# A change to a kernel

A Trainium2 kernel in raw Bass. Each change is traced through the code before it is run; then its result is given, and at the end why.

## The inputs

From the reference program:

~~~python
kernel_name = 'mk_gnn_preln_d2_gnn_r32_82bd08'
~~~

The reference program's inputs, by name, type and shape:

~~~text
x: float32 [50000, 128]
src: int32 [50000]
dst: int32 [50000]
edge_attr_64: float32 [50000, 64]
edge_weight: float32 [50000]
node_vec: float32 [50000]
L0_gnn_W0: float32 [128, 128]
L0_gnn_b0: float32 [128]
L0_gnn_W1: float32 [128, 128]
L0_gnn_b1: float32 [128]
L0_gnn_W2: float32 [128, 128]
L0_gnn_b2: float32 [128]
L0_gnn_g0: float32 [128]
L0_gnn_be0: float32 [128]
L0_gnn_g1: float32 [128]
L0_gnn_be1: float32 [128]
L1_gnn_Wt: float32 [1, 64]
L1_gnn_bt: float32 [64]
L1_gnn_Wq1: float32 [128, 128]
L1_gnn_bq1: float32 [128]
L1_gnn_Wk1: float32 [128, 128]
L1_gnn_bk1: float32 [128]
L1_gnn_Wv1: float32 [128, 128]
L1_gnn_bv1: float32 [128]
L1_gnn_We1: float32 [128, 128]
L1_gnn_Wskip1: float32 [128, 128]
L1_gnn_bskip1: float32 [128]
L1_gnn_Wq2: float32 [128, 128]
L1_gnn_bq2: float32 [128]
L1_gnn_Wk2: float32 [128, 128]
L1_gnn_bk2: float32 [128]
L1_gnn_Wv2: float32 [128, 128]
L1_gnn_bv2: float32 [128]
L1_gnn_We2: float32 [128, 128]
L1_gnn_Wskip2: float32 [128, 128]
L1_gnn_bskip2: float32 [128]
~~~

## The kernel

This version passes the check below. Parts that the changes do not touch are left out, as marked.

~~~python
import math
from contextlib import ExitStack
import concourse.bass as bass
from concourse import mybir
F32 = mybir.dt.float32
I32 = mybir.dt.int32
U32 = mybir.dt.uint32
ALU = mybir.AluOpType
ACT = mybir.ActivationFunctionType
AX = mybir.AxisListType
P = 128
NJ = 8
EG = 7
HALF = NJ // 2
BANK = 512
# ... lines 16 to 23 left out
class Steps:
    def __init__(self, sem, per_group):
        self.sem, self.per_group = sem, per_group
    def start(self, g):
        self.g, self.k = g, 0
    def mark(self, ins):
        ins.then_inc(self.sem, 1)
        self.k += 1
    def wait(self, eng):
        eng.wait_ge(self.sem, self.g * self.per_group + self.k)
    def end(self):
        assert self.k == self.per_group, (self.k, self.per_group)
class State:
    pass
def fresh_semaphores(nc, st, names, primed=None, gpsimd_dma=()):
# ... lines 39 to 41 left out
    for name, credit in (primed or {}).items():
        nc.gpsimd.sem_inc(sems[name], credit)
    nc.all_engine_barrier()
    for name in gpsimd_dma:
        sems[name] = st.ctx.enter_context(nc.semaphore(f"{name}_{st.phase}"))
    return sems
def setup_phase(nc, st, a):
    N, E, EC, NR = st.N, st.E, st.EC, st.NR
    full = E // EC
    rest = E - full * EC
    s = fresh_semaphores(nc, st, ["fill", "load", "load2", "zero", "step", "diag", "bc", "diag2", "tri", "msgpad"])
    with ExitStack() as ctx:
        sb = lambda n, sh, d=F32: ctx.enter_context(nc.sbuf_tensor(n, sh, d))
# ... lines 55 to 62 left out
        block = ctx.enter_context(nc.Block())
        n_w = 0
        @block.gpsimd
        def _(pool):
            nc.gpsimd.memset(zeros[:, :], 0.0).then_inc(s["fill"], 1)
            nc.gpsimd.memset(st.src_i[:, :], 0).then_inc(s["fill"], 1)
            nc.gpsimd.memset(dst_i[:, :], NO_NODE).then_inc(s["fill"], 1)
            nc.gpsimd.memset(next_i[:, :], NO_NODE + 1).then_inc(s["fill"], 1)
            nc.gpsimd.memset(st.ew[:, :], 0.0).then_inc(s["fill"], 1)
            nc.gpsimd.memset(st.nv[:, :], 0.0).then_inc(s["fill"], 1)
            nc.gpsimd.memset(st.ident[:, :], 0.0).then_inc(s["fill"], 1)
            nc.gpsimd.memset(st.tri[:, :], 1.0).then_inc(s["fill"], 1)
            nc.gpsimd.memset(st.ones[:, :], 1.0).then_inc(s["fill"], 1)
            nc.gpsimd.memset(st.eps[:, :], EPS).then_inc(s["fill"], 1)
            nc.gpsimd.memset(st.half_pi[:, :], math.pi / 2).then_inc(s["fill"], 1)
            pool.wait_ge(s["fill"], 11)
            nc.gpsimd.affine_select(out=st.ident[:, :], in_=st.ident[:, :], compare_op=ALU.not_equal, fill=1.0,
                                    base=0, pattern=[[-1, P]], channel_multiplier=1).then_inc(s["tri"], 1)
            nc.gpsimd.affine_select(out=st.tri[:, :], in_=st.tri[:, :], compare_op=ALU.is_gt, fill=0.0,
                                    base=0, pattern=[[1, P]], channel_multiplier=-1).then_inc(s["tri"], 1)
        @block.sync
        def _(sp):
            nonlocal n_w
            plain = [(st.w[0], a["L0_gnn_W0"]), (st.w[1], a["L0_gnn_W1"]), (st.w[2], a["L0_gnn_W2"])]
            for c in range(2):
                for j, name in enumerate(("Wk", "Wv", "Wq", "Wskip")):
                    plain.append((st.w4[:, c, j * P:(j + 1) * P], a[f"L1_gnn_{name}{c + 1}"]))
                    bias = a[f"L1_gnn_b{name[1:]}{c + 1}"]
                    plain.append((st.b4[:, c, j * P:(j + 1) * P],
                                  bias.rearrange("(o n) -> o n", o=1).broadcast_to([P, P])))
                plain.append((st.we[:, c * P:(c + 1) * P], a[f"L1_gnn_We{c + 1}"]))
            for layer in range(3):
                plain.append((st.b0[:, layer, :],
                              a[f"L0_gnn_b{layer}"].rearrange("(o n) -> o n", o=1).broadcast_to([P, P])))
            for j, name in enumerate(("g0", "be0", "g1", "be1")):
                plain.append((st.gb[:, j:j + 1], a[f"L0_gnn_{name}"].rearrange("(n o) -> n o", o=1)))
            TD = st.TD
            plain.append((st.wt[:, :], a["L1_gnn_Wt"].broadcast_to([P, TD])))
            plain.append((st.bt[:, :], a["L1_gnn_bt"].rearrange("(o n) -> o n", o=1).broadcast_to([P, TD])))
            for dst, src in plain:
                sp.dma_start(dst if isinstance(dst, bass.AP) else dst[:, :], src).then_inc(s["load"], 16)
# ... lines 104 to 111 left out
            with nc.allow_non_contiguous_dma(reason="one element per partition"):
# ... lines 113 to 115 left out
            G, tail = st.NGROUPS - 1, st.TAILP
            nvv = st.nv[:, :].rearrange("p (g j) -> p g j", j=NJ)
            sp.dma_start(nvv[:, 0:G, :],
                         a["node_vec"][0:G * P * NJ].rearrange("(g p j) -> p g j", p=P, j=NJ)
                         ).then_inc(s["load2"], 16)
            sp.dma_start(nvv[0:tail, G, :],
                         a["node_vec"][G * P * NJ:N].rearrange("(p j) -> p j", j=NJ)).then_inc(s["load2"], 16)
            sp.wait_ge(s["load"], 16 * n_w)
            sp.wait_ge(s["load2"], 16 * 9)
        @block.scalar
        def _(act):
            act.dma_start(st.msg[0:E, :].rearrange("(p r) d -> p (r d)", p=16),
                          a["edge_attr_64"].rearrange("(p r) d -> p (r d)", p=16),
                          max_dma_last_dim=32768).then_inc(s["msgpad"], 16)
            act.wait_ge(s["fill"], 11)
            pad = (P * EC - E) * st.MD // 16
            act.dma_start(st.msg[E:P * EC, :].rearrange("(p r) d -> p (r d)", p=16),
                          zeros[0:16, 0:pad]).then_inc(s["msgpad"], 16)
            n = 0
            for table, width in ((st.agg0, W0COLS), (st.agg, P)):
                view = table.rearrange("(p r) d -> p (r d)", p=P)
                piece = EC * width // 8
                for k in range(8):
                    act.dma_start(view[:, k * piece:(k + 1) * piece], zeros[:, 0:piece]).then_inc(s["zero"], 16)
                    n += 1
            act.wait_ge(s["zero"], 16 * n)
            act.wait_ge(s["msgpad"], 32)
        @block.vector
        def _(dve):
            chain = Steps(s["step"], 99)
            chain.start(0)
            def link(ins):
                chain.mark(ins)
                chain.wait(dve)
# ... lines 150 to 155 left out
            link(nc.vector.tensor_scalar(st.contn[:, 0:EC - 1], st.cont[:, 1:EC], 1.0, None, ALU.mult))
            link(nc.vector.tensor_tensor(lastf[:, 0:EC - 1], st.dstf[:, 0:EC - 1], st.dstf[:, 1:EC], ALU.not_equal))
            link(nc.vector.tensor_tensor(lastf[:, EC - 1:EC], st.dstf[:, EC - 1:EC], nextf[:, :], ALU.not_equal))
            link(nc.vector.tensor_scalar(tmp[:, :], lastf[:, :], -float(NO_NODE), float(NO_NODE),
                                         ALU.mult, ALU.add))
            link(nc.vector.tensor_tensor(tmp[:, :], tmp[:, :], st.dstf[:, :], ALU.add))
            link(nc.vector.tensor_copy(st.sidx_i[:, :], tmp[:, :]))
            link(nc.vector.tensor_scalar(tmp[:, :], st.dstf[:, :], float(N - 1), None, ALU.min))
            link(nc.vector.tensor_copy(st.qidx_i[:, :], tmp[:, :]))
            link(nc.vector.tensor_scalar(st.pen[:, :], st.cont[:, :], BIG, -BIG, ALU.mult, ALU.add))
            link(nc.vector.tensor_scalar(st.penn[:, :], st.contn[:, :], BIG, -BIG, ALU.mult, ALU.add))
            first, last = st.dstf[:, 0:1], st.dstf[:, EC - 1:EC]
            link(nc.vector.tensor_scalar(st.in_first[:, :], st.dstf[:, :], first, None, ALU.is_equal))
            link(nc.vector.tensor_scalar(st.in_last[:, :], st.dstf[:, :], last, None, ALU.is_equal))
            link(nc.vector.tensor_tensor(ends[:, 0:1], first, last, ALU.not_equal))
            link(nc.vector.tensor_scalar(st.two_ended[:, :], ends[:, 0:1], 1.0, None, ALU.mult))
            link(nc.vector.tensor_tensor(ends[:, 1:2], ends[:, 0:1], lastf[:, EC - 1:EC], ALU.max))
            link(nc.vector.tensor_scalar(ends[:, 2:3], ends[:, 1:2], -float(NO_NODE), float(NO_NODE),
                                         ALU.mult, ALU.add))
            link(nc.vector.tensor_tensor(ends[:, 3:4], ends[:, 2:3], first, ALU.add))
            link(nc.vector.tensor_copy(st.carry_to[:, :], ends[:, 3:4]))
            link(nc.vector.tensor_copy(st.carry_from[:, :], first))
            dve.wait_ge(s["tri"], 2)
            link(nc.vector.tensor_scalar(diag[:, 0, :], st.ident[:, :], first, None, ALU.mult))
            chain.mark(nc.vector.tensor_scalar(diag[:, 1, :], st.ident[:, :], last, None, ALU.mult))
            dve.sem_inc(s["diag2"], 1)
            chain.wait(dve)
            nc.vector.memset(ends[:, 0:1], 0.0).then_inc(s["diag"], 1)
            dve.wait_ge(s["bc"], 1)
            for m, (row, col) in enumerate(((0, first), (1, first), (0, last), (1, last))):
                link(nc.vector.tensor_scalar(st.same[:, m, :], st.psA[:, 0, row * P:(row + 1) * P], col, None,
                                             ALU.is_equal))
            link(nc.vector.tensor_tensor(st.carry[:, :], st.same[:, 2, :], st.tri[:, :], ALU.mult))
            link(nc.vector.tensor_scalar(st.pen_same[:, :, :], st.same[:, :, :], BIG, -BIG, ALU.mult, ALU.add))
        @block.tensor
        def _(pe):
            pe.wait_ge(s["diag"], 1)
# ... lines 193 to 198 stand in the diff
    norm = kind in ("first", "deg", "sage")
    sage = kind in ("deg", "sage")
    has_z = kind != "first"
    nload = (agg is not None) + (add is not None) + (resid is not None)
    wide_n = wide is not None
    units = NJ if wide_n else NJ // HALF
# ... lines 205 to 214 stand in the diff
    z_stored = (s["z_stored0"], s["z_stored1"])
    acols = W0COLS if kind == "deg" else P
    ycols = W0COLS if kind == "deg" else P
    grouped = lambda t: t.rearrange("(g p j) d -> p g j d", p=P, j=NJ)
    with ExitStack() as ctx:
        sb = lambda n, sh, d=F32: ctx.enter_context(nc.sbuf_tensor(f"{n}_{st.phase}", sh, d))
        A = sb("A", [P, 2, NJ, acols]) if agg is not None else None
# ... lines 222 to 227 stand in the diff
        std = sb("std", [P, 2, NJ])
        rstd = sb("rstd", [P, 2, NJ])
        deg1 = sb("deg1", [P, 2, NJ])
        inv = sb("inv", [P, 2, NJ])
        hT = sb("hT", [P, 2, NJ * P]) if kind != "final" else None
        O = sb("O", [P, 2, NJ, ocols]) if kind != "final" else None
        psA, psB = st.psA, st.psB
        block = ctx.enter_context(nc.Block())
        def load(sp, g, slot, tail):
            for tile, table in ((A, agg), (Y, add), (X, resid)):
                if tile is None:
                    continue
                if table.shape[0] == N and tail:
                    src = table[G * P * NJ:N, :].rearrange("(p j) d -> p j d", j=NJ)
                    sp.dma_start(tile[0:st.TAILP, slot, :, :], src).then_inc(loaded[slot], 16)
                else:
                    src = grouped(table[0:G * P * NJ, :]) if table.shape[0] == N else grouped(table)
                    sp.dma_start(tile[:, slot:slot + 1, :, :].rearrange("p g j d -> p g (j d)"),
                                 src[:, bass.ds(g, 1), :, :].rearrange("p g j d -> p g (j d)")
                                 ).then_inc(loaded[slot], 16)
        def consumed(sp, g):
            if norm:
                sp.wait_ge(s["normed"], g * NJ + NJ + 2 * NJ)
            elif kind == "final":
                sp.wait_ge(s["z_out"], g + 1)
            else:
                sp.wait_ge(s["z_ready"], g + 3)
        def store(sp, g, slot, tail):
            if final is not None:
                sp.wait_ge(s["z_out"], g + 1)
                if final.shape[0] == N and tail:
                    sp.dma_start(final[G * P * NJ:N, :].rearrange("(p j) d -> p j d", j=NJ),
                                 Z[0:st.TAILP, slot, :, :]).then_inc(z_stored[slot], 16)
                else:
                    dst = grouped(final[0:G * P * NJ, :]) if final.shape[0] == N else grouped(final)
                    sp.dma_start(dst[:, bass.ds(g, 1), :, :].rearrange("p g j d -> p g (j d)"),
                                 Z[:, slot:slot + 1, :, :].rearrange("p g j d -> p g (j d)")
                                 ).then_inc(z_stored[slot], 16)
            if nst:
                sp.wait_ge(s["y_out"], (g + 1) * units + 4)
                if first_table:
                    sp.wait_ge(s["nv_put"], g + 1)
                for table, lo, hi in stores:
                    sp.dma_start(grouped(table)[:, bass.ds(g, 1), :, :].rearrange("p g j d -> p (g j) d"),
                                 O[:, slot, :, lo:hi]).then_inc(stored[slot], 16)
        def retire(sp, slot, i):
            if final is not None:
                sp.wait_ge(z_stored[slot], 16 * (i + 1))
                sp.sem_inc(s["z_free"], 1)
            if nst:
                sp.wait_ge(stored[slot], 16 * nst * (i + 1))
                sp.sem_inc(s["o_free"], 1)
        @block.sync
        def _(sp):
            def store_then_load(g, slot, tail=False):
                store(sp, g, slot, False)
                consumed(sp, g)
                load(sp, g + 2, slot, tail)
            load(sp, 0, 0, False)
            load(sp, 1, 1, False)
            store_then_load(0, 0)
            with sp.Fori(0, G // 2 - 2) as i:
                store_then_load(2 * i + 1, 1)
                retire(sp, 0, i)
                store_then_load(2 * i + 2, 0)
                retire(sp, 1, i)
            last = G // 2 - 2
            store_then_load(2 * last + 1, 1)
            retire(sp, 0, last)
            store_then_load(2 * last + 2, 0, tail=True)
            retire(sp, 1, last)
            store(sp, G - 1, 1, False)
            retire(sp, 0, last + 1)
# ... lines 301 to 353 stand in the diff
                    chain.wait(dve)
                    chain.mark(nc.vector.tensor_scalar(st.inv[:, bass.ds(g * NJ, NJ)], inv[:, slot, :], 1.0, None,
# ... lines 356 to 363 stand in the diff
                if resid is not None and kind != "first":
                    dve.wait_ge(loaded[slot], 16 * nload * (i + 1))
                    nc.vector.tensor_tensor(z, z, X[:, slot, :, :], ALU.add).then_inc(s["z_out"], 1)
                    dve.wait_ge(s["z_out"], g + 1)
                if norm:
                    for j in range(NJ):
                        chain.mark(nc.vector.bn_stats(bn[:, slot, j, :], Z[:, slot, j, :]))
                    chain.wait(dve)
                    dve.sem_inc(s["fence"], 1)
                    for j in range(NJ):
                        ins = nc.vector.bn_aggr(mv[:, slot, j, :], bn[:, slot, j, :])
                        if j < NJ - 1:
# ... lines 376 to 407 stand in the diff
                    out = hT[:, slot, half * BANK:(half + 1) * BANK]
                    src = psA[:, 2 * slot + half, :]
                    if kind == "conv":
                        ins = act.activation(out, src, ACT.Copy)
                    elif affine is None:
                        ins = act.activation(out, src, ACT.Relu)
                    else:
# ... lines 415 to 431 stand in the diff
                    pe.wait_ge(s["z_ready"], g + 3)
                pe.wait_ge(s["h_ready"], g * 2 + 2)
# ... lines 434 to 439 stand in the diff
                    pe.wait_ge(s["y_out"], g * units + u + 1)
                    if wide_n:
                        ins = nc.tensor.matmul(psB[:, u % 4, :], hT[:, slot, u * P:(u + 1) * P],
                                               st.w4[:, wide, :], start=True, stop=True)
                    else:
                        for j in range(HALF):
                            t = u * HALF + j
                            ins = nc.tensor.matmul(psB[:, 2 * slot + u, j * P:(j + 1) * P],
# ... lines 448 to 454 stand in the diff
            body(2 * i + slot, slot, i)
def segment_sum_phase(nc, st, table, cols, agg, embed=False, take_rel=False, weighted=None):
    EC, NG = st.EC, st.EC // EG
    TD, MD = st.TD, st.MD
    names = ["idx_copied", "sidx_copied", "fence", "summed", "rel", "start",
             "msg0", "msg1", "step", "ang", "tenc", "tposed", "eat", "e_done", "e_out", "e_st0", "e_st1",
             "v0", "v1", "weighted", "tail",
             "sums_free", "eb_free"]
    primed = dict(summed=2 * EG, sums_free=2, rel=2, weighted=2, tenc=2, ang=2, tposed=2 * EG,
                  eat=4, e_done=8, e_out=4, eb_free=2)
    s = fresh_semaphores(nc, st, names, primed, gpsimd_dma=("rows0", "rows1", "scat0", "scat1"))
    rows_in, scat = (s["rows0"], s["rows1"]), (s["scat0"], s["scat1"])
    msg_in, e_st, v_in = (s["msg0"], s["msg1"]), (s["e_st0"], s["e_st1"]), (s["v0"], s["v1"])
    with ExitStack() as ctx:
        sb = lambda n, sh, d=F32: ctx.enter_context(nc.sbuf_tensor(f"{n}_{st.phase}", sh, d))
        gidx = sb("gidx", [P, 2, EG], I32)
        sidx = sb("sidx", [P, 2, EG], I32)
        rows = sb("rows", [P, 2, EG, cols])
        sums = sb("sums", [P, 2, EG, cols])
        V = sb("V", [P, 2, EG, P]) if weighted else None
        if embed:
            EA = sb("EA", [P, 2, EG, TD + MD])
            ang = sb("ang", [P, 2, EG, TD])
            turn = sb("turn", [P, EG, TD])
            eaT = sb("eaT", [P, 2, EG * P])
            EB = sb("EB", [P, 2, EG, 2 * P])
        psA, psB = st.psA, st.psB
        block = ctx.enter_context(nc.Block())
        @block.gpsimd
        def _(pool):
            def gathers(g, slot):
                pool.wait_ge(s["summed"], EG * g + EG)
                if take_rel:
                    pool.wait_ge(s["rel"], g + 1)
                pool.sem_inc(s["fence"], 1)
                nc.gpsimd.tensor_copy(gidx[:, slot, :], st.src_i[:, bass.ds(g * EG, EG)]
                                      ).then_inc(s["idx_copied"], 1)
                pool.wait_ge(s["idx_copied"], g + 1)
                pool.sem_inc(s["fence"], 1)
                for j in range(EG):
                    nc.gpsimd.indirect_dma_start(rows[:, slot, j, :], None, table[:, :],
                                                 bass.IndirectOffsetOnAxis(gidx[:, slot, j:j + 1], 0)
                                                 ).then_inc(rows_in[slot], 16)
            def retire(slot, i):
                pool.wait_ge(scat[slot], 16 * EG * (i + 1))
                pool.sem_inc(s["sums_free"], 1)
            def scatters(g, slot, midway=None):
                nc.gpsimd.tensor_copy(sidx[:, slot, :], st.sidx_i[:, bass.ds(g * EG, EG)]
# ... lines 503 to 505 left out
                pool.sem_inc(s["fence"], 1)
                for j in range(EG):
                    if j == 3 and midway is not None:
                        retire(*midway)
                    nc.gpsimd.indirect_dma_start(agg[:, :], bass.IndirectOffsetOnAxis(sidx[:, slot, j:j + 1], 0),
                                                 sums[:, slot, j, :], None, bounds_check=st.NR - 1,
                                                 oob_is_err=False).then_inc(scat[slot], 16)
            if weighted:
                scatters(0, 0)
                with pool.Fori(0, NG // 2 - 1) as i:
# ... lines 516 to 518 left out
            else:
# ... lines 520 to 522 left out
                with pool.Fori(0, NG // 2 - 1) as i:
                    gathers(2 * i + 2, 0)
                    retire(0, i)
                    scatters(2 * i + 1, 1)
                    gathers(2 * i + 3, 1)
                    retire(1, i)
                    scatters(2 * i + 2, 0)
                retire(0, NG // 2 - 1)
                scatters(NG - 1, 1)
            retire(1, NG // 2 - 1)
        @block.vector
        def _(dve):
            nc.vector.memset(sums[:, 1, EG - 1, :], 0.0).then_inc(s["start"], 1)
            dve.wait_ge(s["start"], 1)
            chain = Steps(s["step"], 6)
            def body(g, slot, i):
                if weighted:
                    dve.wait_ge(v_in[slot], 16 * (i + 1))
                    att = st.alpha[:, :, bass.ds(g * EG, EG)].rearrange("p h t -> p t h")
                    nc.vector.tensor_tensor(rows[:, slot, :, :].rearrange("p t (h c) -> p t h c", h=HEADS),
                                            V[:, slot, :, :].rearrange("p t (h c) -> p t h c", h=HEADS),
                                            att.unsqueeze(3).broadcast_to([P, EG, HEADS, P // HEADS]),
                                            ALU.mult).then_inc(s["weighted"], 1)
# ... lines 546 to 549 left out
                for j in range(EG):
                    before = sums[:, slot, j - 1, :] if j else sums[:, 1 - slot, EG - 1, :]
                    dve.wait_ge(s["summed"], EG * g + j + 2 * EG)
                    nc.vector.scalar_tensor_tensor(
                        sums[:, slot, j, :], before, st.cont[:, bass.ds(g * EG + j, 1)], rows[:, slot, j, :],
                        ALU.mult, ALU.add).then_inc(s["summed"], 1)
                if take_rel:
                    nc.vector.tensor_tensor(st.rel[:, bass.ds(g * EG, EG)], rows[:, slot, :, P],
                                            st.ew[:, bass.ds(g * EG, EG)], ALU.subtract).then_inc(s["rel"], 1)
                if embed:
# ... lines 560 to 562 left out
                    chain.mark(nc.vector.tensor_tensor(
                        a, st.rel[:, bass.ds(g * EG, EG)].unsqueeze(2).broadcast_to([P, EG, TD]),
                        st.wt[:, :].unsqueeze(1).broadcast_to([P, EG, TD]), ALU.mult))
                    chain.wait(dve)
                    chain.mark(nc.vector.tensor_tensor(
                        a, a, st.bt[:, :].unsqueeze(1).broadcast_to([P, EG, TD]), ALU.add))
                    chain.wait(dve)
                    chain.mark(nc.vector.tensor_scalar(turn[:, :, :], a, 1.0 / (2 * math.pi), MAGIC,
                                                       ALU.mult, ALU.add))
                    chain.wait(dve)
                    chain.mark(nc.vector.tensor_scalar(turn[:, :, :], turn[:, :, :], MAGIC, None, ALU.subtract))
                    chain.wait(dve)
                    chain.mark(nc.vector.scalar_tensor_tensor(a, turn[:, :, :], -TWO_PI_HI, a, ALU.mult, ALU.add))
                    chain.wait(dve)
                    chain.mark(nc.vector.scalar_tensor_tensor(a, turn[:, :, :], -TWO_PI_LO, a, ALU.mult, ALU.add))
                    chain.wait(dve)
                    nc.vector.scalar_tensor_tensor(a, a, -1.0, a, ALU.mult, ALU.max).then_inc(s["ang"], 1)
                    chain.end()
            edge_groups(dve, NG, body)
            dve.wait_ge(s["summed"], EG * NG + 2 * EG)
            nc.vector.tensor_copy(st.tail[:, 0:cols], sums[:, 1, EG - 1, :]).then_inc(s["tail"], 1)
        if weighted:
            @block.sync
            def _(sp):
                def body(g, slot, i):
                    sp.wait_ge(s["weighted"], g + 1)
                    sp.dma_start(V[:, slot, :, :],
                                 st.vj[:, bass.ds(g * EG, EG), :]).then_inc(v_in[slot], 16)
                edge_groups(sp, NG, body)
# ... lines 592 to 594 left out
        def _(sp):
            def load(g, slot):
                sp.dma_start(EA[:, slot, :, TD:TD + MD],
                             st.msg.rearrange("(p t) d -> p t d", p=P)[:, bass.ds(g * EG, EG), :]
                             ).then_inc(msg_in[slot], 16)
            def store(g, slot):
                sp.wait_ge(s["e_out"], 4 * g + 4 + 4)
                for c in range(2):
                    sp.dma_start(st.e[c][:, bass.ds(g * EG, EG), :],
                                 EB[:, slot, :, c * P:(c + 1) * P]).then_inc(e_st[slot], 16)
            def load_next_then_store(g, slot):
                sp.wait_ge(s["tposed"], EG * g + EG + 2 * EG)
                load(g + 2, slot)
                store(g, slot)
            def retire(slot, i):
                sp.wait_ge(e_st[slot], 32 * (i + 1))
                sp.sem_inc(s["eb_free"], 1)
# ... lines 612 to 627 left out
        def _(act):
            def body(g, slot, i):
                act.wait_ge(s["ang"], g + 3)
                act.wait_ge(s["tposed"], EG * g + EG)
                act.activation(EA[:, slot, :, 0:TD], ang[:, slot, :, :], ACT.Sin, scale=-1.0,
                               bias=st.half_pi[:, 0:1]).then_inc(s["tenc"], 1)
                for half in range(2):
                    n = (4 if half == 0 else EG - 4) * P
                    act.wait_ge(s["tposed"], EG * g + (4 if half == 0 else EG) + 2 * EG)
                    act.wait_ge(s["e_done"], 4 * g + 4)
                    act.activation(eaT[:, slot, half * BANK:half * BANK + n], psA[:, 2 * slot + half, 0:n],
                                   ACT.Copy).then_inc(s["eat"], 1)
                for b in range(4):
# ... lines 641 to 643 left out
                    act.activation(EB[:, slot, 2 * b:2 * b + n, :],
                                   psB[:, b, 0:n * 2 * P].rearrange("p (t d) -> p t d", d=2 * P),
                                   ACT.Copy).then_inc(s["e_out"], 1)
            edge_groups(act, NG, body)
        @block.tensor
        def _(pe):
            def body(g, slot, i):
                pe.wait_ge(s["tenc"], g + 3)
                pe.wait_ge(msg_in[slot], 16 * (i + 1))
                pe.wait_ge(s["eat"], 2 * g + 2)
                for j in range(EG):
                    nc.tensor.transpose(psA[:, 2 * slot + j // 4, (j % 4) * P:(j % 4 + 1) * P],
                                        EA[:, slot, j, :], st.ident[:, :]).then_inc(s["tposed"], 1)
                for b in range(4):
                    if b in (0, 2):
                        pe.wait_ge(s["eat"], 2 * g + b // 2 + 1 + 4)
                    pe.wait_ge(s["e_out"], 4 * g + b + 1)
                    for j in range(2 * b, min(2 * b + 2, EG)):
                        ins = nc.tensor.matmul(psB[:, b, (j % 2) * 2 * P:(j % 2 + 1) * 2 * P],
                                               eaT[:, slot, j * P:(j + 1) * P], st.we[:, :],
                                               start=True, stop=True)
                    ins.then_inc(s["e_done"], 1)
            edge_groups(pe, NG, body)
def carry_phase(nc, st, agg, cols):
    s = fresh_semaphores(nc, st, ["c", "sum"], gpsimd_dma=("got", "put"))
    with ExitStack() as ctx:
        row = ctx.enter_context(nc.sbuf_tensor(f"row_{st.phase}", [P, cols], F32))
        block = ctx.enter_context(nc.Block())
        @block.tensor
        def _(pe):
            nc.tensor.matmul(st.psA[:, 0, 0:cols], st.carry[:, :], st.tail[:, 0:cols],
                             start=True, stop=True).then_inc(s["c"], 1)
        @block.gpsimd
        def _(pool):
            nc.gpsimd.indirect_dma_start(row[:, :], None, agg[:, :],
                                         bass.IndirectOffsetOnAxis(st.carry_from[:, 0:1], 0)
                                         ).then_inc(s["got"], 16)
            pool.wait_ge(s["sum"], 1)
            nc.gpsimd.indirect_dma_start(agg[:, :], bass.IndirectOffsetOnAxis(st.carry_to[:, 0:1], 0),
                                         row[:, :], None, bounds_check=st.NR - 1,
                                         oob_is_err=False).then_inc(s["put"], 16)
            pool.wait_ge(s["put"], 16)
        @block.vector
        def _(dve):
            dve.wait_ge(s["c"], 1)
            dve.wait_ge(s["got"], 16)
            nc.vector.tensor_tensor(row[:, :], row[:, :], st.psA[:, 0, 0:cols], ALU.add).then_inc(s["sum"], 1)
def score_phase(nc, st, conv):
    EC, NG = st.EC, st.EC // EG
# ... lines 693 to 697 left out
    with ExitStack() as ctx:
        sb = lambda n, sh, d=F32: ctx.enter_context(nc.sbuf_tensor(f"{n}_{st.phase}", sh, d))
# ... lines 700 to 705 left out
        block = ctx.enter_context(nc.Block())
        @block.gpsimd
        def _(pool):
            def body(g, slot, i):
                pool.wait_ge(s["scored"], g + 1)
                pool.sem_inc(s["fence"], 1)
                for side, index in ((0, st.src_i), (1, st.qidx_i)):
                    nc.gpsimd.tensor_copy(idx[:, slot, side, :], index[:, bass.ds(g * EG, EG)]
                                          ).then_inc(s["idx_copied"], 1)
                pool.wait_ge(s["idx_copied"], 2 * g + 2)
                pool.sem_inc(s["fence"], 1)
                for j in range(EG):
                    nc.gpsimd.indirect_dma_start(KV[:, slot, j, :], None, st.kv[:, :],
                                                 bass.IndirectOffsetOnAxis(idx[:, slot, 0, j:j + 1], 0)
                                                 ).then_inc(got[slot], 16)
                    nc.gpsimd.indirect_dma_start(Q[:, slot, j, :], None, st.q[:, :],
                                                 bass.IndirectOffsetOnAxis(idx[:, slot, 1, j:j + 1], 0)
                                                 ).then_inc(got[slot], 16)
            edge_groups(pool, NG, body)
        @block.sync
        def _(sp):
            def load(g, slot):
                sp.dma_start(Eb[:, slot, :, :], st.e[conv][:, bass.ds(g * EG, EG), :]).then_inc(e_in[slot], 16)
            def store(g, slot):
                sp.wait_ge(s["v_ready"], g + 3)
                sp.dma_start(st.vj[:, bass.ds(g * EG, EG), :], V[:, slot, :, :]).then_inc(v_st[slot], 16)
            def store_then_load(g, slot):
                store(g, slot)
                sp.wait_ge(s["scored"], g + 3)
                load(g + 2, slot)
            def retire(slot, i):
                sp.wait_ge(v_st[slot], 16 * (i + 1))
                sp.sem_inc(s["v_free"], 1)
# ... lines 739 to 754 left out
        def _(dve):
            chain = Steps(s["step"], 3)
            def body(g, slot, i):
# ... lines 758 to 765 left out
                chain.wait(dve)
                chain.mark(nc.vector.tensor_tensor(Q[:, slot, :, :], k, Q[:, slot, :, :], ALU.mult))
                chain.wait(dve)
# ... lines 769 to 771 left out
                chain.wait(dve)
                nc.vector.tensor_scalar(st.alpha[:, :, bass.ds(g * EG, EG)].rearrange("p h t -> p t h"),
                                        dots[:, slot, :].rearrange("p (t h) -> p t h", h=HEADS), scale, None,
                                        ALU.mult).then_inc(s["scored"], 1)
                chain.end()
            edge_groups(dve, NG, body)
def softmax_phase(nc, st):
    EC = st.EC
    s = fresh_semaphores(nc, st, ["step", "d", "m", "e", "x", "t", "u"])
    H = HEADS
    with ExitStack() as ctx:
        sb = lambda n, sh, d=F32: ctx.enter_context(nc.sbuf_tensor(f"{n}_{st.phase}", sh, d))
# ... lines 784 to 792 left out
        block = ctx.enter_context(nc.Block())
        inside = (st.in_first, st.in_last)
        @block.vector
        def _(dve):
            chain = Steps(s["step"], 999)
            chain.start(0)
            def link(ins):
                chain.mark(ins)
                chain.wait(dve)
# ... lines 802 to 858 left out
        def _(act):
            act.wait_ge(s["x"], 1)
            act.activation(st.alpha[:, :, :], st.alpha[:, :, :], ACT.Exp).then_inc(s["e"], 1)
        @block.tensor
        def _(pe):
            pe.wait_ge(s["d"], 1)
            for side in range(2):
                for h in range(H):
                    ins = nc.tensor.matmul(st.psA[:, side, h * P:(h + 1) * P], st.ones[:, :],
                                           diag[:, side * H + h, :], start=True, stop=True)
            ins.then_inc(s["m"], 1)
            pe.wait_ge(s["t"], 1)
            for side in range(2):
                for other in range(2):
                    mask = st.same[:, 2 * other + side, :]
                    ins = nc.tensor.matmul(st.psB[:, 0, side * H:(side + 1) * H], mask,
                                           part[:, other * H:(other + 1) * H],
                                           start=(other == 0), stop=(other == 1))
            ins.then_inc(s["u"], 1)
def build(nc, a, out):
    st = State()
    st.N, D = a["x"].shape
    st.E = a["src"].shape[0]
    st.MD = a["edge_attr_64"].shape[1]
    st.TD = a["L1_gnn_Wt"].shape[1]
    assert D == P and st.TD + st.MD == P
    st.NGROUPS = -(-st.N // (P * NJ))
    st.NR = st.NGROUPS * P * NJ
    st.TAILP = (st.N - (st.NGROUPS - 1) * P * NJ) // NJ
    st.EC = -(-st.E // (P * 2 * EG)) * 2 * EG
    assert st.TAILP * NJ == st.N - (st.NGROUPS - 1) * P * NJ and st.NGROUPS % 2 == 1
    assert st.E // st.EC == P - 1 and st.NR < NO_NODE and st.NR == P * st.EC
    EC, NR, N = st.EC, st.NR, st.N
    dram = lambda n, sh: nc.dram_tensor(n, sh, F32, kind="Internal").ap()
    st.msg = dram("msg_padded", [P * EC, st.MD])
    table0 = dram("table0", [NR, W0COLS])
    table1, table2 = dram("table1", [NR, P]), dram("table2", [NR, P])
    st.agg0, st.agg = dram("agg0", [NR, W0COLS]), dram("agg", [NR, P])
    x1 = dram("x1", [NR, P])
    st.kv, st.q, st.skip = dram("kv", [NR, 2 * P]), dram("q", [NR, P]), dram("skip", [NR, P])
    skip2 = dram("skip2", [NR, P])
    st.e = [dram(f"edge_emb{c}", [P, EC, P]) for c in range(2)]
    st.vj = dram("vj", [P, EC, P])
    with ExitStack() as ctx:
        sb = lambda n, sh, d=F32: ctx.enter_context(nc.sbuf_tensor(n, sh, d))
        st.src_i, st.sidx_i, st.qidx_i = sb("src_i", [P, EC], I32), sb("sidx_i", [P, EC], I32), sb("qidx_i", [P, EC], I32)
        st.dstf, st.ew, st.rel = sb("dstf", [P, EC]), sb("ew", [P, EC]), sb("rel", [P, EC])
        st.cont, st.contn, st.pen, st.penn = (sb(n, [P, EC]) for n in ("cont", "contn", "pen", "penn"))
        st.in_first, st.in_last = sb("in_first", [P, EC]), sb("in_last", [P, EC])
        st.nv, st.inv = sb("nv", [P, NR // P]), sb("inv_deg", [P, NR // P])
        st.alpha = sb("alpha", [P, HEADS, EC])
        st.ident, st.tri, st.ones = sb("ident", [P, P]), sb("tri", [P, P]), sb("ones", [P, P])
        st.carry = sb("carry", [P, P])
        st.same, st.pen_same = sb("same", [P, 4, P]), sb("pen_same", [P, 4, P])
        st.tail = sb("tail", [P, W0COLS])
        st.two_ended = sb("two_ended", [P, 1])
        st.carry_to, st.carry_from = sb("carry_to", [P, 1], I32), sb("carry_from", [P, 1], I32)
        st.eps, st.half_pi = sb("eps", [P, 1]), sb("half_pi", [P, 1])
        st.w = [sb(f"w{i}", [P, P]) for i in range(3)]
        st.w4, st.b4 = sb("w4", [P, 2, 4 * P]), sb("b4", [P, 2, 4 * P])
        st.we = sb("we", [P, 2 * P])
        st.b0 = sb("b0", [P, 3, P])
        st.gb = sb("gb", [P, 4])
        st.wt, st.bt = sb("wt", [P, st.TD]), sb("bt", [P, st.TD])
        st.psA = ctx.enter_context(nc.psum_tensor("psA", [P, 4, BANK], F32))
        st.psB = ctx.enter_context(nc.psum_tensor("psB", [P, 4, BANK], F32))
        st.pool = [ctx.enter_context(nc.semaphore(f"phase_sem{i}")) for i in range(28)]
        st.phase, st.ctx = 0, ctx
# ... lines 927 to 932 left out
        run(segment_sum_phase, table0, W0COLS, st.agg0, take_rel=True)
        run(carry_phase, st.agg0, W0COLS)
        run(node_phase, "deg", agg=st.agg0, add=table0, bias=0, w=1, affine=0, stores=[(table1, 0, P)])
        run(segment_sum_phase, table1, P, st.agg, embed=True)
# ... lines 937 to 941 left out
        run(node_phase, "sage", agg=st.agg, add=table2, resid=a["x"], bias=2, wide=0, stores=tables(st.skip),
            final=x1)
        for conv in range(2):
# ... lines 945 to 972 left out
~~~

## The check

Each version is built for the chip and then run in the instruction-level simulator with its race detector on. The run must end, and the outputs must be finite and agree with the reference within bounds. A version can fail by a data race, a semaphore race, a deadlock, NaN or inf, wrong values, a read of memory that it has not written, or a refusal by the build. The simulator fills memory that was never written with NaN and refuses most reads of bytes that still belong to an earlier tile. The race detector takes semaphore waits and drains, with what follows from them, as order. Queue order serves between TensorE's matmuls and transposes, except in the row-tile case below; on another engine it does not order a compute instruction's write after an earlier compute instruction's read, whatever the distance. It also counts as data races, when nothing orders them, two engines on one PSUM bank and 32-partition quadrant, reads included; two matmuls from different row tiles of one tiling mode into one bank and quadrant; and two Pool instructions in which different Q7 cores both read or both write the same 16 partitions, the cores being counted from each operand's start partition. A wait on an engine's compute instruction covers its earlier compute instructions. Most reads of SBUF or PSUM bytes last written under another tensor's name are refused, padding included.

## Change 1, to the kernel above

~~~diff
--- before.py
+++ after.py
@@ -193,6 +193,23 @@
             nc.tensor.matmul(st.psA[:, 0, 0:P], st.ones[:, :], diag[:, 0, :], start=True, stop=True)
             nc.tensor.matmul(st.psA[:, 0, P:2 * P], st.ones[:, :], diag[:, 1, :],
                              start=True, stop=True).then_inc(s["bc"], 1)
+def pipelined(eng, groups, stages):
+    deepest = max(lag for _, lag in stages)
+    lo = -(-deepest // 2)
+    hi = groups // 2
+    def step(k):
+        for body, lag in stages:
+            if 0 <= k - lag < groups:
+                body(k - lag, (k - lag) % 2, (k - lag) // 2)
+    for k in range(2 * lo):
+        step(k)
+    with eng.Fori(lo, hi) as pair:
+        for c in range(2):
+            for body, lag in stages:
+                d = (c - lag) // 2
+                body(2 * pair + (c - lag), (c - lag) % 2, pair + d if d else pair)
+    for k in range(2 * hi, groups + deepest):
+        step(k)
 def node_phase(nc, st, kind, agg=None, add=None, resid=None, bias=None, w=None, wide=None, affine=None,
                stores=(), final=None, first_table=False):
     N, NR, G = st.N, st.NR, st.NGROUPS - 1
@@ -205,10 +222,10 @@
     ocols = BANK if wide_n else (W0COLS if first_table else P)
     names = ["loaded0", "loaded1", "z_ready", "step", "stats", "std", "normed", "tposed", "h_ready", "y_done",
              "y_out", "nv_put", "stored0", "stored1", "z_out", "z_stored0", "z_stored1", "ones",
-             "fence", "o_free", "z_free"]
+             "fence", "o_free", "z_free", "taken", "step_b"]
     nst = len(stores)
     primed = dict(z_ready=2, normed=2 * NJ, tposed=2 * NJ, h_ready=4, y_done=2 * units, y_out=4,
-                  o_free=2, z_free=2)
+                  o_free=2, z_free=2, taken=2)
     s = fresh_semaphores(nc, st, names, primed)
     loaded = (s["loaded0"], s["loaded1"])
     stored = (s["stored0"], s["stored1"])
@@ -222,6 +239,7 @@
         Y = sb("Y", [P, 2, NJ, ycols]) if add is not None else None
         X = sb("X", [P, 2, NJ, P]) if resid is not None else None
         Z = sb("Z", [P, 2, NJ, P]) if has_z else X
+        S = sb("S", [P, 2, NJ, P]) if sage else Z
         nrm = sb("nrm", [P, 2, NJ, P]) if norm else Z
         bn = sb("bn", [P, 2, NJ, 6])
         mv = sb("mv", [P, 2, NJ, 2])
@@ -301,53 +319,42 @@
             store(sp, G, 0, True)
             retire(sp, 1, last + 1)
             retire(sp, 0, last + 2)
-        def over_groups(eng, body):
-            with eng.Fori(0, G // 2) as i:
-                for slot in range(2):
-                    body(2 * i + slot, slot, i)
-            body(G, 0, G // 2)
         if has_z:
             @block.gpsimd
             def _(pool):
                 def body(g, slot, i):
                     pool.wait_ge(loaded[slot], 16 * nload * (i + 1))
-                    if norm:
-                        pool.wait_ge(s["normed"], g * NJ + NJ)
+                    if sage:
+                        pool.wait_ge(s["taken"], g + 1)
                     elif kind == "conv":
                         pool.wait_ge(s["tposed"], g * NJ + NJ)
-                    if final is not None:
+                    else:
                         pool.wait_ge(s["z_free"], g + 1)
-                    nc.gpsimd.tensor_tensor(Z[:, slot, :, :], A[:, slot, :, 0:P], Y[:, slot, :, 0:P],
+                    nc.gpsimd.tensor_tensor(S[:, slot, :, :], A[:, slot, :, 0:P], Y[:, slot, :, 0:P],
                                             ALU.add).then_inc(s["z_ready"], 1)
-                over_groups(pool, body)
+                pipelined(pool, G + 1, [(body, 0)])
         @block.vector
         def _(dve):
             if first_table:
                 for slot in range(2):
                     nc.vector.memset(O[:, slot, :, P + 1:W0COLS], 1.0).then_inc(s["ones"], 1)
                 dve.wait_ge(s["ones"], 2)
-            per = 0
-            if kind == "deg":
-                per += 3
-            if sage:
-                per += 2
-            if norm:
-                per += NJ + (NJ - 1) + 1
-            chain = Steps(s["step"], per)
+            chain = Steps(s["step"], (3 if kind == "deg" else 0) + (1 if sage else 0)
+                          + (2 * NJ - 1 if norm else 0))
+            chain_b = Steps(s["step_b"], 1)
             bcast = lambda ap: ap.unsqueeze(2).broadcast_to([P, NJ, P])
-            def body(g, slot, i):
+            def statistics(g, slot, i):
                 chain.start(g)
                 z = Z[:, slot, :, :]
-                if has_z and kind != "conv":
+                if has_z:
                     dve.wait_ge(s["z_ready"], g + 3)
-                if kind in ("first", "final"):
+                if kind in ("first", "deg", "final"):
                     dve.wait_ge(loaded[slot], 16 * nload * (i + 1))
                 if first_table:
                     dve.wait_ge(s["o_free"], g + 1)
                     nc.vector.tensor_scalar(O[:, slot, :, P], st.nv[:, bass.ds(g * NJ, NJ)], 1.0, None,
                                             ALU.mult).then_inc(s["nv_put"], 1)
                 if kind == "deg":
-                    dve.wait_ge(loaded[slot], 16 * nload * (i + 1))
                     chain.mark(nc.vector.tensor_scalar(deg1[:, slot, :], A[:, slot, :, P + 1], 1.0, None, ALU.add))
                     chain.wait(dve)
                     chain.mark(nc.vector.reciprocal(inv[:, slot, :], deg1[:, slot, :]))
@@ -356,8 +363,11 @@
                                                        ALU.mult))
                     chain.wait(dve)
                 if sage:
-                    chain.mark(nc.vector.tensor_tensor(z, z, bcast(st.inv[:, bass.ds(g * NJ, NJ)]), ALU.mult))
-                    chain.wait(dve)
+                    if final is not None:
+                        dve.wait_ge(s["z_free"], g + 1)
+                    nc.vector.tensor_tensor(z, S[:, slot, :, :], bcast(st.inv[:, bass.ds(g * NJ, NJ)]),
+                                            ALU.mult).then_inc(s["taken"], 1)
+                    dve.wait_ge(s["taken"], g + 3)
                     chain.mark(nc.vector.tensor_tensor(
                         z, z, st.b0[:, bias, :].unsqueeze(1).broadcast_to([P, NJ, P]), ALU.add))
                     chain.wait(dve)
@@ -376,32 +386,38 @@
                             chain.mark(ins)
                     ins.then_inc(s["stats"], 1)
                     chain.wait(dve)
-                    dve.wait_ge(s["stats"], g + 1)
-                    dve.wait_ge(s["std"], g + 1)
-                    chain.mark(nc.vector.reciprocal(rstd[:, slot, :], std[:, slot, :]))
-                    chain.wait(dve)
-                    dve.wait_ge(s["tposed"], g * NJ + NJ)
-                    for j in range(NJ):
-                        nc.vector.tensor_scalar(nrm[:, slot, j, :], Z[:, slot, j, :], mv[:, slot, j, 0:1],
-                                                rstd[:, slot, j:j + 1], ALU.subtract,
-                                                ALU.mult).then_inc(s["normed"], 1)
-                if wide_n:
-                    for u in range(units):
-                        dve.wait_ge(s["y_done"], g * units + u + 1 + 2 * units)
-                        dve.wait_ge(s["o_free"], g + 1)
-                        nc.vector.tensor_tensor(O[:, slot, u, :], psB[:, u % 4, :], st.b4[:, wide, :],
-                                                ALU.add).then_inc(s["y_out"], 1)
                 chain.end()
-            over_groups(dve, body)
+            def normalise(g, slot, i):
+                chain_b.start(g)
+                dve.wait_ge(s["std"], g + 1)
+                chain_b.mark(nc.vector.reciprocal(rstd[:, slot, :], std[:, slot, :]))
+                chain_b.wait(dve)
+                dve.wait_ge(s["tposed"], g * NJ + NJ)
+                for j in range(NJ):
+                    nc.vector.tensor_scalar(nrm[:, slot, j, :], Z[:, slot, j, :], mv[:, slot, j, 0:1],
+                                            rstd[:, slot, j:j + 1], ALU.subtract,
+                                            ALU.mult).then_inc(s["normed"], 1)
+            def products_out(g, slot, i):
+                dve.wait_ge(s["o_free"], g + 1)
+                for u in range(units):
+                    dve.wait_ge(s["y_done"], g * units + u + 1 + 2 * units)
+                    nc.vector.tensor_tensor(O[:, slot, u, :], psB[:, u % 4, :], st.b4[:, wide, :],
+                                            ALU.add).then_inc(s["y_out"], 1)
+            stages = [(statistics, 0)] if norm or kind == "final" else []
+            if norm:
+                stages.append((normalise, 1))
+            if wide_n:
+                stages.append((products_out, 2 if norm else 0))
+            pipelined(dve, G + 1, stages)
         if kind == "final":
             return
         @block.scalar
         def _(act):
-            def body(g, slot, i):
-                if norm:
-                    act.wait_ge(s["stats"], g + 1)
-                    act.activation(std[:, slot, :], mv[:, slot, :, 1], ACT.Sqrt,
-                                   bias=st.eps[:, 0:1]).then_inc(s["std"], 1)
+            def deviation(g, slot, i):
+                act.wait_ge(s["stats"], g + 1)
+                act.activation(std[:, slot, :], mv[:, slot, :, 1], ACT.Sqrt,
+                               bias=st.eps[:, 0:1]).then_inc(s["std"], 1)
+            def features(g, slot, i):
                 for half in range(2):
                     act.wait_ge(s["tposed"], g * NJ + (half + 1) * HALF + 2 * NJ)
                     act.wait_ge(s["y_done"], g * units + units)
@@ -415,17 +431,20 @@
                         ins = act.activation(out, src, ACT.Relu, scale=st.gb[:, affine:affine + 1],
                                              bias=st.gb[:, affine + 1:affine + 2])
                     ins.then_inc(s["h_ready"], 1)
-                if not wide_n:
-                    for u in range(units):
-                        act.wait_ge(s["y_done"], g * units + u + 1 + 2 * units)
-                        act.wait_ge(s["o_free"], g + 1)
-                        act.activation(O[:, slot, HALF * u:HALF * (u + 1), 0:P],
-                                       psB[:, 2 * slot + u, :].rearrange("p (j d) -> p j d", d=P),
-                                       ACT.Copy).then_inc(s["y_out"], 1)
-            over_groups(act, body)
+            def products_out(g, slot, i):
+                act.wait_ge(s["o_free"], g + 1)
+                for u in range(units):
+                    act.wait_ge(s["y_done"], g * units + u + 1 + 2 * units)
+                    act.activation(O[:, slot, HALF * u:HALF * (u + 1), 0:P],
+                                   psB[:, 2 * slot + u, :].rearrange("p (j d) -> p j d", d=P),
+                                   ACT.Copy).then_inc(s["y_out"], 1)
+            stages = [(deviation, 0), (features, 1)] if norm else [(features, 0)]
+            if not wide_n:
+                stages.append((products_out, 2))
+            pipelined(act, G + 1, stages)
         @block.tensor
         def _(pe):
-            def body(g, slot, i):
+            def transposes(g, slot, i):
                 if norm:
                     pe.wait_ge(s["normed"], g * NJ + NJ + 2 * NJ)
                 else:
@@ -434,6 +453,7 @@
                 for j in range(NJ):
                     nc.tensor.transpose(psA[:, 2 * slot + j // HALF, (j % HALF) * P:(j % HALF + 1) * P],
                                         nrm[:, slot, j, :], st.ident[:, :]).then_inc(s["tposed"], 1)
+            def products(g, slot, i):
                 for u in range(units):
                     if u % (units // 2) == 0:
                         pe.wait_ge(s["h_ready"], g * 2 + u // (units // 2) + 1 + 4)
@@ -448,7 +468,7 @@
                                                    hT[:, slot, t * P:(t + 1) * P], st.w[w][:, :],
                                                    start=True, stop=True)
                     ins.then_inc(s["y_done"], 1)
-            over_groups(pe, body)
+            pipelined(pe, G + 1, [(transposes, 0), (products, 1)])
 def edge_groups(eng, total, body):
     with eng.Fori(0, total // 2) as i:
         for slot in range(2):
~~~

### Trace

1. The diff, hunk by hunk.
- Hunk 1 adds `pipelined`: prologue, `Fori(lo, hi)` over pairs, epilogue; step k runs each stage at group k − lag.
- Hunk 2 adds semaphores `taken` (primed 2) and `step_b`.
- Hunk 3 adds SBUF tile `S` for sage kinds, else an alias of `Z`.
- Hunk 4 removes `over_groups`; Pool writes `S` and waits on `taken`, `tposed` or `z_free`; the `normed` wait goes; the count of `chain` changes; `chain_b` is added.
- Hunk 5: the multiply reads `S`, writes `z`, increments `taken`, behind `z_free` when `final` is set.
- Hunk 6 splits DVE into `statistics` (lag 0), `normalise` (1), `products_out` (2 or 0), drops the DVE wait on `stats`, and splits ACT into `deviation` and `features`.
- Hunk 7: ACT `products_out` at lag 2.
- Hunks 8 and 9: PE `transposes` (0), `products` (1); banks of `psA`, `psB`.

2. `pipelined` indices. `groups = G + 1` is odd. With deepest 2: lo = 1, prologue k = 0, 1; the loop covers k = 2 to G − 1; the epilogue covers G to G + 2. For c = 0, lag 1: g = 2·pair − 1, slot 1, d = −1, i = pair − 1, which equals g // 2. For lag 2: slot c, i = pair − 1. Every stage sees each group 0..G once. The names list goes from 21 to 23, under the 28 of `st.pool`.

3. Chain counts. First: 8 `bn_stats` + 7 `bn_aggr` marks = 15. Sage: bias add 1 + 15 = 16. Deg: 3 + 1 + 15 = 19. Final: 0. All match `per_group`. `chain_b` marks once per group, wait g + 1.

4. `S` and `taken`. Pool group g waits `taken >= g + 1`; with the prime of 2 that is g − 1 multiplies done, so group g − 2 has read `S[slot]`. DVE waits `z_ready >= g + 3` before reading `S`. `taken >= g + 3` is DVE's own multiply of g, ordering the bias add. Are `A` and `Y` still held against the next load? `consumed` waits `normed` through group g, which follows DVE's wait on `z_ready`. Closed.

5. DVE order per step k: statistics(k), normalise(k − 1), products_out(k − 2). So statistics(g) directly follows step g − 1, whose `normalise(g − 2)` reads `Z[:, slot, j, :]` and `mv[:, slot, j, 0:1]` of the same slot as g. In the old code Pool wrote `Z` behind `pool.wait_ge(s["normed"], g * NJ + NJ)`; that wait is removed and the writer of `Z` is now DVE. Does any wait order `tensor_tensor(z, S[:, slot, :, :], ...)` of group g after those eight `tensor_scalar` reads?

6. Kind "first". `Z` is `X`, written only by loads. statistics(2) waits `loaded[0] >= 32`; that load was issued after `consumed(sp, 0)`, `normed >= 24`, so normalise(0) is complete and the `mv` rewrite is ordered. The same holds for every later g. This phase closes.

7. Kind "deg". statistics(g) has `dve.wait_ge(loaded[slot], ...)`, same cover as step 6. Besides, three chain marks with `chain.wait(dve)` precede the multiply, and a wait on a DVE instruction covers earlier DVE ones.

8. Kind "sage". No `loaded` wait precedes the multiply, but `dve.wait_ge(s["z_ready"], g + 3)` does. Pool group g waited `loaded[slot] >= 16 * nload * (i + 1)`; load g was issued by SP after `consumed(sp, g − 2)`, `normed >= (g − 2)·8 + 24`. For g = 2 that is 24, all eight reads of group 0. The order follows through SP, the DMA, Pool and `z_ready`. The suspicion of step 5 closes for all norm kinds. With `final`, `z_free >= g + 1` keeps the store of `Z` for g − 2 ahead of the write. The `X` read waits `loaded`.

9. The small tiles. `std[slot]`: ACT deviation(g) waits `stats >= g + 1`, the last `bn_aggr` of g, which covers the reciprocal of g − 2. `rstd[slot]`: reciprocal(g) follows `std >= g + 1`, hence `stats` of g, hence normalise(g − 2). `mv` read by normalise(g): `std >= g + 1` implies `stats`, replacing the dropped wait. `mv` rewrite in g against the Sqrt of g − 2: normalise(g − 2) waited `std`, earlier on DVE. `nrm[slot]`: `tposed >= g·8 + 8` covers transposes of g − 2. `bn[slot]`: `bn_stats`(g) follows `loaded` or the `taken` wait.

10. PSUM. `psA` banks 2·slot + half: transposes(g) wait `h_ready >= 2g + 2`, features of g − 2 done; ACT half 0 reads bank 2·slot after 4 transposes while PE writes bank 2·slot + 1. `psB` non-wide: `y_out >= 2g + u + 1` with prime 4 means unit (g − 2, u) copied, same bank. Wide: `y_out >= 8g + u + 1` means the unit four earlier is copied, same bank u % 4. `hT[slot]`: `y_done >= g·units + units` covers products of g − 2.

11. Deadlock, non-wide norm. PE order: T0, T1, P0, T2, P1. ACT step k: dev(k), feat(k − 1), out(k − 2). P(g) needs feat(g) at ACT step g + 1 and out(g − 2) at step g. out(g) at step g + 2 needs P(g), which follows T(g + 1), needing normalise(g + 1), after statistics(g + 2), needing load g + 2. SP issues load g + 2 only after `store(sp, g, slot, False)`, which waits `y_out >= (g + 1) * units + 4`.

12. Numbers, phase "first" with stores (`first_table`, `table0`; the call is left out, but "deg" is printed with `stores=[(table1, 0, P)]`, units = 2). SP: load 0, load 1, then `store_then_load(0, 0)` waits `y_out >= 6`, i.e. both copies of out(0). ACT out(0) is at step 2, after deviation(2), which waits `stats >= 3`. DVE statistics(2) waits `loaded[0] >= 16·nload·2` (and in "deg" `z_ready >= 5`, Pool waiting the same `loaded`). That is load 2, which SP issues after the store of group 0. The cycle: SP waits ACT out(0); ACT waits DVE statistics(2); DVE waits load 2; load 2 is behind SP's wait.

13. Is the SP block changed so that the load goes first? The printed lines read `store(sp, g, slot, False)`, `consumed(sp, g)`, `load(sp, g + 2, slot, tail)`, and no hunk touches them. Step 2 of ACT exists with deviation(2) since `Fori(0, G // 2 - 2)` implies G of at least 4. No other instruction increments `y_out` in a non-wide phase; it stays at its prime of 4. In "first" statistics(2) also waits `o_free >= 3`, which needs `retire(sp, 0, 0)`, later still on SP.

14. Remaining kinds. Wide sage: products_out(0) sits behind statistics(2) on DVE, the same cycle. Conv: products_out at lag 0 needs P(g), behind T(g + 1), needing load g + 1 only, which is issued earlier. Final has one stage. The size of `S` is 2·8·128·4 = 8 KiB per partition; the total cannot be formed.

15. Weighing. No race precedes the stall: groups 0 and 1 use fresh slots, and steps 4 to 10 close the reuse hazards. The cycle of step 12 holds on every schedule in the first norm node phase with stores, at the latest "deg". The forecast is a deadlock with SP at `y_out >= 6`.

Verdict before the run: it deadlocks (chance of passing: 2 in 100).

### Result

The version deadlocked.

~~~text
DeadlockException: Deadlock detected!
simulate(): machine quiescent with 6 timeline(s) still parked — deadlock:
  The program has branches, so an instruction said to be still to come may never run.
  Core 0: SP is stuck at I-277 (EventSemaphore, just before kernel.py:289): phase_sem10 (Sem110) is 4 and must be >= 6. PL I-899 (EventSemaphore) would add 2, but comes 9 instructions after I-882, where PL is stuck; 105 more instructions would add to it.
  Core 0: PE is stuck at I-725 (EventSemaphore, just before kernel.py:454): phase_sem6 (Sem106) is 24 and must be >= 32. PL I-1444 (EventSemaphore, just after kernel.py:40) would add 16, but comes 195 instructions after I-882, where PL is stuck; 167 more instructions would add to it.
  Core 0: DVE is stuck at I-7995 (FusedRegOps, just before kernel.py:355): phase_sem0 (Sem100) is 16 and must be >= 32. PL I-924 (TensorCopy, kernel.py:510) would add 1, but comes 21 instructions after I-882, where PL is stuck; 225 more instructions would add to it.
  Core 0: PL is stuck at I-882 (EventSemaphore): barrier_Pool_Activation_PE_DVE_SP_gather (Sem96) is 0 and must be >= 4. SP I-879 (Drain) would add 1, but comes 40 instructions after I-277, where SP is stuck; 235 more instructions would add to it.
  Core 0: ACT is stuck at I-620 (Activation, kernel.py:418): phase_sem4 (Sem104) is 2 and must be >= 3. PL I-897 (EventSemaphore, just after kernel.py:40) would add 2, but comes 7 instructions after I-882, where PL is stuck; 38 more instructions would add to it.
~~~

## Trying a fix

Steps 12 and 13 found it: SP holds at `y_out` (`phase_sem10`) 4 of 6, DVE at `loaded0` (`phase_sem0`) 16 of 32, ACT at `stats` 2 of 3. A repair needs loads before stores, and the `o_free` and `z_free` waits of `statistics` freed from products of the same slot.

~~~diff
--- before.py
+++ after.py
@@ -271,5 +271,5 @@
             else:
                 sp.wait_ge(s["z_ready"], g + 3)
-        def store(sp, g, slot, tail):
+        def store(sp, g, slot, i, tail):
             if final is not None:
                 sp.wait_ge(s["z_out"], g + 1)
@@ -282,4 +282,7 @@
                                  Z[:, slot:slot + 1, :, :].rearrange("p g j d -> p g (j d)")
                                  ).then_inc(z_stored[slot], 16)
+            if final is not None:
+                sp.wait_ge(z_stored[slot], 16 * (i + 1))
+                sp.sem_inc(s["z_free"], 1)
             if nst:
                 sp.wait_ge(s["y_out"], (g + 1) * units + 4)
@@ -290,7 +293,4 @@
                                  O[:, slot, :, lo:hi]).then_inc(stored[slot], 16)
         def retire(sp, slot, i):
-            if final is not None:
-                sp.wait_ge(z_stored[slot], 16 * (i + 1))
-                sp.sem_inc(s["z_free"], 1)
             if nst:
                 sp.wait_ge(stored[slot], 16 * nst * (i + 1))
@@ -298,24 +298,24 @@
         @block.sync
         def _(sp):
-            def store_then_load(g, slot, tail=False):
-                store(sp, g, slot, False)
+            def load_then_store(g, slot, i, tail=False):
                 consumed(sp, g)
                 load(sp, g + 2, slot, tail)
+                store(sp, g, slot, i, False)
             load(sp, 0, 0, False)
             load(sp, 1, 1, False)
-            store_then_load(0, 0)
+            load_then_store(0, 0, 0)
             with sp.Fori(0, G // 2 - 2) as i:
-                store_then_load(2 * i + 1, 1)
+                load_then_store(2 * i + 1, 1, i)
                 retire(sp, 0, i)
-                store_then_load(2 * i + 2, 0)
+                load_then_store(2 * i + 2, 0, i + 1)
                 retire(sp, 1, i)
             last = G // 2 - 2
-            store_then_load(2 * last + 1, 1)
+            load_then_store(2 * last + 1, 1, last)
             retire(sp, 0, last)
-            store_then_load(2 * last + 2, 0, tail=True)
+            load_then_store(2 * last + 2, 0, last + 1, tail=True)
             retire(sp, 1, last)
-            store(sp, G - 1, 1, False)
+            store(sp, G - 1, 1, last + 1, False)
             retire(sp, 0, last + 1)
-            store(sp, G, 0, True)
+            store(sp, G, 0, last + 2, True)
             retire(sp, 1, last + 1)
             retire(sp, 0, last + 2)
@@ -351,8 +351,4 @@
                 if kind in ("first", "deg", "final"):
                     dve.wait_ge(loaded[slot], 16 * nload * (i + 1))
-                if first_table:
-                    dve.wait_ge(s["o_free"], g + 1)
-                    nc.vector.tensor_scalar(O[:, slot, :, P], st.nv[:, bass.ds(g * NJ, NJ)], 1.0, None,
-                                            ALU.mult).then_inc(s["nv_put"], 1)
                 if kind == "deg":
                     chain.mark(nc.vector.tensor_scalar(deg1[:, slot, :], A[:, slot, :, P + 1], 1.0, None, ALU.add))
@@ -404,7 +400,13 @@
                     nc.vector.tensor_tensor(O[:, slot, u, :], psB[:, u % 4, :], st.b4[:, wide, :],
                                             ALU.add).then_inc(s["y_out"], 1)
+            def table_column(g, slot, i):
+                dve.wait_ge(s["o_free"], g + 1)
+                nc.vector.tensor_scalar(O[:, slot, :, P], st.nv[:, bass.ds(g * NJ, NJ)], 1.0, None,
+                                        ALU.mult).then_inc(s["nv_put"], 1)
             stages = [(statistics, 0)] if norm or kind == "final" else []
             if norm:
                 stages.append((normalise, 1))
+            if first_table:
+                stages.append((table_column, 2 if norm else 0))
             if wide_n:
                 stages.append((products_out, 2 if norm else 0))
~~~

Load g + 2 now needs only `consumed(sp, g)`. `z_free` is raised before SP waits on `y_out`, and the table column is written at lag 2, behind `retire` of group g − 2, so every wait points to earlier work. Each DMA semaphore is still waited out before its slot is reused. The risks are the register offset of `st.nv` with a negative constant, and a race in later phases that the deadlock hid. Chance of passing: 82 in 100.

The patched version passed the check.

The pass confirms that the build takes the offset of `st.nv` at lag 2 and that every phase ends; the patched version was not run on a chip. The patch cures the fault, though no run tested a hunk alone. The forecast's "needs only `consumed(sp, g)`" is false: SP must also get through `store` and its `y_out` wait for group g − 1. With `final`, `store` now waits out its own DMA of `Z` before it goes on to the `y_out` wait.

## Why change 1 failed

The rule comes from the code: an engine cannot pass `wait_ge` before the count arrives, so a cycle of waits never opens.

The old kernel had the same SP order, but `over_groups` finished group g on each engine before starting the next, so `y_out` never depended on load g + 2.

A chip would hang as well; the Trainium skill's "Debugging Trainium Hangs" names unsatisfiable semaphore waits as a cause.

The trace in hindsight. Step 12 decided it, and its cycle holds; step 11's chain through T(g + 1) and normalise(g + 1) holds too. Step 13 named another cycle, `o_free >= 3` inside `statistics(2)`. No step named a further one: in "sage" with `final`, `statistics(2)` waits `z_free >= 3`, which `retire(sp, 0, 0)` raised after the `y_out` wait of group 1. The first run reached neither of these two.

Step 12 rested on the left-out call for "first". That this call sets `first_table`, on which the `o_free` cycle and the moved `nv` write rest, is not printed either. The count of 16 against 32 gives `nload` = 1, and Pool already waits at the barrier with no block to run, which shows that phase.

The first run stopped before any slot was reloaded, so it did not test what steps 4 to 10 say of the reuse of a slot. The patched version leaves the waits among the compute engines as they are, moves the wait on `o_free` with the `nv` write, and met no race in the simulator. No run reached the wide-sage cycle of step 14. The open space sum in step 14 is settled: the build accepted `S`.

To carry over. When compute engines are given stage lags, walk the unchanged DMA queue too: check that each wait it makes for group g's output comes after every load that the lagged producer must pass first. Do the same for buffer-free waits such as `o_free` and `z_free` left in an early stage.
